# Per-parity completion semaphores for the accumulating output adds of the expert tiles, with lighter ordering among the last adds

A Trainium2 kernel in raw Bass, reviewed for correctness before it was run.

## The reference

~~~python
import numpy as np
import jax
import jax.numpy as jnp
def _softmax(x, axis=-1):
    return jax.nn.softmax(x, axis=axis)
def _gelu(x):
    return jax.nn.gelu(x, approximate=True)
def _silu(x):
    return jax.nn.silu(x)
def _sigmoid(x):
    return jax.nn.sigmoid(x)
def _layernorm(x, axis=-1, eps=1e-05):
    m = jnp.mean(x, axis=axis, keepdims=True)
    v = jnp.var(x, axis=axis, keepdims=True)
    return (x - m) / jnp.sqrt(v + eps)
def _scatter_add(tgt, idx, src, axis=0):
    return tgt.at[idx].add(src)
def _segment_sum(src, seg, n):
    return jax.ops.segment_sum(src, seg, n)
kernel_name = 'mk_decoder_preln_d1_seqx_r4_9ad3fe'
def setup_inputs(seed: int=0):
    np.random.seed(seed)
    _w = jnp.asarray
    def _rec_inputs():
        import jax
        import jax.numpy as jnp
        _rk = jax.random.key(seed)
        x = -0.0003929 + 0.9999 * jax.random.normal(jax.random.fold_in(_rk, 1), (16, 128, 256), jnp.float32)
        _lenS = 128 - jax.random.randint(jax.random.fold_in(_rk, 7), (16,), 0, max(1, 128 // 4) + 1, jnp.int32)
        _lenS2 = 128 - jax.random.randint(jax.random.fold_in(_rk, 8), (16,), 0, max(1, 128 // 4) + 1, jnp.int32)
        _ctx_1024P = jax.random.normal(jax.random.fold_in(_rk, 11), (16, 16, 256), jnp.float32)
        _ctx_1024c = jax.random.dirichlet(jax.random.fold_in(_rk, 511), 0.3 * jnp.ones((16,), jnp.float32), (16, 128))
        _ctx_1024t = jnp.einsum('bsk,bkd->bsd', _ctx_1024c, _ctx_1024P)
        _ctx_1024t = _ctx_1024t * jax.lax.rsqrt(jnp.mean(jnp.square(_ctx_1024t)) + 1e-12) * 0.953939
        ctx_1024 = 2.81802e-05 + 1.00001 * (_ctx_1024t + 0.3 * jax.random.normal(jax.random.fold_in(_rk, 611), (16, 128, 256), jnp.float32))
        return (x, ctx_1024)
    x, ctx_1024 = _rec_inputs()
    def _L0_attn_setup():
        import jax, jax.numpy as jnp
        import numpy as np
        B, T, C = (2, 512, 256)
        H, L = (16, 72)
        D_HEAD = C // H
        key = jax.random.key(seed)
        ks = jax.random.split(key, 7)
        s = 0.02
        return {'x': jax.random.normal(ks[0], (B, T, C), dtype=jnp.float32), 'latent_w': jax.random.normal(ks[1], (C, L), dtype=jnp.float32) * s, 'latent_b': jax.random.normal(ks[2], (L,), dtype=jnp.float32) * s, 'Wd_w': jax.random.normal(ks[3], (H, C, L), dtype=jnp.float32) * s, 'Wd_b': jax.random.normal(ks[4], (H, L), dtype=jnp.float32) * s, 'out_w': jax.random.normal(ks[5], (H * L, C), dtype=jnp.float32) * s, 'out_b': jax.random.normal(ks[6], (C,), dtype=jnp.float32) * s}
    _L0_attn_all = _L0_attn_setup()
    _L0_attn_in = {k: v for k, v in _L0_attn_all.items() if k in ('latent_w', 'latent_b', 'Wd_w', 'Wd_b', 'out_w', 'out_b')}
    del _L0_attn_all
    def _L0_xattn_setup():
        import jax, jax.numpy as jnp
        import numpy as np
        B_SZ, T_LEN, C_DIM = (4, 1024, 256)
        def _wkv_scan(ek, v, ew):
            def step(carry, xt):
                A, Bd = carry
                ekt, vt = xt
                out = (A, Bd)
                A2 = ew * A + ekt * vt
                B2 = ew * Bd + ekt
                return ((A2, B2), out)
            init = (jnp.zeros_like(ek[:, 0]), jnp.zeros_like(ek[:, 0]))
            xs = (jnp.moveaxis(ek, 1, 0), jnp.moveaxis(v, 1, 0))
            _, (A, Bd) = jax.lax.scan(step, init, xs)
            return (jnp.moveaxis(A, 0, 1), jnp.moveaxis(Bd, 0, 1))
        def _birwkv(r, k, v, w, u):
            wc = w.reshape(-1)
            uc = u.reshape(-1)
            ew = jnp.exp(wc)
            ek = jnp.exp(k)
            Af, Bf = _wkv_scan(ek, v, ew)
            Ab, Bb = _wkv_scan(ek[:, ::-1], v[:, ::-1], ew)
            Ab = Ab[:, ::-1]
            Bb = Bb[:, ::-1]
            cur = jnp.exp(uc + k)
            wkv = (Af + Ab + cur * v) / (Bf + Bb + cur)
            return jax.nn.sigmoid(r) * wkv
        key = jax.random.key(seed)
        k1, k2, k3, k4, k5 = jax.random.split(key, 5)
        r = jax.random.normal(k1, (B_SZ, T_LEN, C_DIM), dtype=jnp.float32)
        k = jax.random.normal(k2, (B_SZ, T_LEN, C_DIM), dtype=jnp.float32)
        v = jax.random.normal(k3, (B_SZ, T_LEN, C_DIM), dtype=jnp.float32)
        w = -(0.3 + jax.random.uniform(k4, (1, 1, C_DIM), dtype=jnp.float32))
        u = jax.random.normal(k5, (1, 1, C_DIM), dtype=jnp.float32) * 0.1
        return {'r': r, 'k': k, 'v': v, 'w': w, 'u': u}
    _L0_xattn_all = _L0_xattn_setup()
    _L0_xattn_in = {k: v for k, v in _L0_xattn_all.items() if k in ('w', 'u')}
    del _L0_xattn_all
    def _L0_ffn_setup():
        import jax, jax.numpy as jnp
        import numpy as np
        JITTER_EPS = 0.01
        NEG_INF = -jnp.inf
        def sparsemixer_eval(scores, jitter_eps):
            m1 = jnp.max(scores, axis=-1, keepdims=True)
            ind1 = jnp.argmax(scores, axis=-1)
            factor1 = jnp.maximum(jnp.abs(scores), m1)
            mask1 = jax.lax.stop_gradient((m1 - scores) / factor1 > 2.0 * jitter_eps)
            gates1 = jax.nn.softmax(jnp.where(mask1, NEG_INF, scores), axis=-1)
            mult1 = jnp.take_along_axis(gates1, ind1[:, None], axis=-1)[:, 0]
            E = scores.shape[-1]
            onehot1 = ind1[:, None] == jnp.arange(E)[None, :]
            masked_scores = jnp.where(onehot1, NEG_INF, scores)
            m2 = jnp.max(masked_scores, axis=-1, keepdims=True)
            ind2 = jnp.argmax(masked_scores, axis=-1)
            factor2 = jnp.maximum(jnp.abs(scores), m2)
            mask2 = jax.lax.stop_gradient((m2 - scores) / factor2 > 2.0 * jitter_eps)
            gates2 = jax.nn.softmax(jnp.where(mask2, NEG_INF, masked_scores), axis=-1)
            mult2 = jnp.take_along_axis(gates2, ind2[:, None], axis=-1)[:, 0]
            multiplier = jnp.stack([mult1, mult2], axis=-1)
            selected = jnp.stack([ind1, ind2], axis=-1)
            return (multiplier, selected)
        key = jax.random.key(seed)
        k0, k1, k2, k3, k4 = jax.random.split(key, 5)
        B, S, H, F, E = (2, 256, 256, 512, 8)
        scale = 0.02
        return {'hidden_states': jax.random.normal(k0, (B, S, H), dtype=jnp.float32), 'router_w': jax.random.normal(k1, (E, H), dtype=jnp.float32) * scale, 'w_gate': jax.random.normal(k2, (E, F, H), dtype=jnp.float32) * scale, 'w_up': jax.random.normal(k3, (E, F, H), dtype=jnp.float32) * scale, 'w_down': jax.random.normal(k4, (E, H, F), dtype=jnp.float32) * scale}
    _L0_ffn_all = _L0_ffn_setup()
    _L0_ffn_in = {k: v for k, v in _L0_ffn_all.items() if k in ('router_w', 'w_gate', 'w_up', 'w_down')}
    del _L0_ffn_all
    return {'x': x, 'ctx_1024': ctx_1024, 'L0_attn_latent_w': _L0_attn_in['latent_w'], 'L0_attn_latent_b': _L0_attn_in['latent_b'], 'L0_attn_Wd_w': _L0_attn_in['Wd_w'], 'L0_attn_Wd_b': _L0_attn_in['Wd_b'], 'L0_attn_out_w': _L0_attn_in['out_w'], 'L0_attn_out_b': _L0_attn_in['out_b'], 'L0_xattn_w': _L0_xattn_in['w'], 'L0_xattn_u': _L0_xattn_in['u'], 'L0_ffn_router_w': _L0_ffn_in['router_w'], 'L0_ffn_w_gate': _L0_ffn_in['w_gate'], 'L0_ffn_w_up': _L0_ffn_in['w_up'], 'L0_ffn_w_down': _L0_ffn_in['w_down']}
def reference(x, ctx_1024, L0_attn_latent_w, L0_attn_latent_b, L0_attn_Wd_w, L0_attn_Wd_b, L0_attn_out_w, L0_attn_out_b, L0_xattn_w, L0_xattn_u, L0_ffn_router_w, L0_ffn_w_gate, L0_ffn_w_up, L0_ffn_w_down):
    import jax
    import jax.numpy as jnp
    def _L0_attn_ref(x, latent_w, latent_b, Wd_w, Wd_b, out_w, out_b):
        import jax, jax.numpy as jnp
        import numpy as np
        B, T, C = (2, 512, 256)
        H, L = (16, 72)
        D_HEAD = C // H
        b, t, c = x.shape
        h = Wd_w.shape[0]
        d_head = c // h
        Wdkv = x @ latent_w + latent_b
        q = jnp.einsum('btc,hcl->bhtl', x, Wd_w) + Wd_b[None, :, None, :]
        scores = jnp.einsum('bhtl,bsl->bhts', q, Wdkv) / jnp.asarray(np.sqrt(d_head), dtype=x.dtype)
        causal = jnp.tril(jnp.ones((t, t), dtype=bool))
        scores = jnp.where(causal[None, None, :, :], scores, -jnp.inf)
        attn = jax.nn.softmax(scores, axis=-1)
        y = jnp.einsum('bhts,bsl->bhtl', attn, Wdkv)
        z = jnp.transpose(y, (0, 2, 1, 3)).reshape(b, t, h * Wdkv.shape[-1])
        return z @ out_w + out_b
    def _L0_xattn_ref(r, k, v, w, u):
        import jax, jax.numpy as jnp
        import numpy as np
        B_SZ, T_LEN, C_DIM = (4, 1024, 256)
        def _wkv_scan(ek, v, ew):
            def step(carry, xt):
                A, Bd = carry
                ekt, vt = xt
                out = (A, Bd)
                A2 = ew * A + ekt * vt
                B2 = ew * Bd + ekt
                return ((A2, B2), out)
            init = (jnp.zeros_like(ek[:, 0]), jnp.zeros_like(ek[:, 0]))
            xs = (jnp.moveaxis(ek, 1, 0), jnp.moveaxis(v, 1, 0))
            _, (A, Bd) = jax.lax.scan(step, init, xs)
            return (jnp.moveaxis(A, 0, 1), jnp.moveaxis(Bd, 0, 1))
        def _birwkv(r, k, v, w, u):
            wc = w.reshape(-1)
            uc = u.reshape(-1)
            ew = jnp.exp(wc)
            ek = jnp.exp(k)
            Af, Bf = _wkv_scan(ek, v, ew)
            Ab, Bb = _wkv_scan(ek[:, ::-1], v[:, ::-1], ew)
            Ab = Ab[:, ::-1]
            Bb = Bb[:, ::-1]
            cur = jnp.exp(uc + k)
            wkv = (Af + Ab + cur * v) / (Bf + Bb + cur)
            return jax.nn.sigmoid(r) * wkv
        return _birwkv(r, k, v, w, u)
    def _L0_ffn_ref(hidden_states, router_w, w_gate, w_up, w_down):
        import jax, jax.numpy as jnp
        import numpy as np
        JITTER_EPS = 0.01
        NEG_INF = -jnp.inf
        def sparsemixer_eval(scores, jitter_eps):
            m1 = jnp.max(scores, axis=-1, keepdims=True)
            ind1 = jnp.argmax(scores, axis=-1)
            factor1 = jnp.maximum(jnp.abs(scores), m1)
            mask1 = jax.lax.stop_gradient((m1 - scores) / factor1 > 2.0 * jitter_eps)
            gates1 = jax.nn.softmax(jnp.where(mask1, NEG_INF, scores), axis=-1)
            mult1 = jnp.take_along_axis(gates1, ind1[:, None], axis=-1)[:, 0]
            E = scores.shape[-1]
            onehot1 = ind1[:, None] == jnp.arange(E)[None, :]
            masked_scores = jnp.where(onehot1, NEG_INF, scores)
            m2 = jnp.max(masked_scores, axis=-1, keepdims=True)
            ind2 = jnp.argmax(masked_scores, axis=-1)
            factor2 = jnp.maximum(jnp.abs(scores), m2)
            mask2 = jax.lax.stop_gradient((m2 - scores) / factor2 > 2.0 * jitter_eps)
            gates2 = jax.nn.softmax(jnp.where(mask2, NEG_INF, masked_scores), axis=-1)
            mult2 = jnp.take_along_axis(gates2, ind2[:, None], axis=-1)[:, 0]
            multiplier = jnp.stack([mult1, mult2], axis=-1)
            selected = jnp.stack([ind1, ind2], axis=-1)
            return (multiplier, selected)
        B, S, H = hidden_states.shape
        E = router_w.shape[0]
        x = hidden_states.reshape(-1, H)
        T = x.shape[0]
        logits = x @ router_w.T
        routing_weights, selected = sparsemixer_eval(logits, JITTER_EPS)
        tok = jnp.arange(T)
        dense_w = jnp.zeros((T, E), dtype=x.dtype)
        dense_w = dense_w.at[tok, selected[:, 0]].add(routing_weights[:, 0])
        dense_w = dense_w.at[tok, selected[:, 1]].add(routing_weights[:, 1])
        out = jnp.zeros_like(x)
        for e in range(E):
            h = jax.nn.silu(x @ w_gate[e].T) * (x @ w_up[e].T)
            out = out + dense_w[:, e:e + 1] * (h @ w_down[e].T)
        return out.reshape(B, S, H)
    x = x + _L0_attn_ref(_layernorm(x, axis=-1), L0_attn_latent_w, L0_attn_latent_b, L0_attn_Wd_w, L0_attn_Wd_b, L0_attn_out_w, L0_attn_out_b)
    x = x + _L0_xattn_ref(_layernorm(x, axis=-1), ctx_1024, ctx_1024, L0_xattn_w, L0_xattn_u)
    x = x + _L0_ffn_ref(_layernorm(x, axis=-1), L0_ffn_router_w, L0_ffn_w_gate, L0_ffn_w_up, L0_ffn_w_down)
    return x
_drawn_inputs = setup_inputs
def setup_inputs(seed=0):
    import zlib
    import numpy as np
    out = dict(_drawn_inputs(seed))
    spreads = {}
    factors = {'L0_attn_latent_b': 4.628,
     'L0_attn_Wd_w': 5.832,
     'L0_attn_Wd_b': 64.0,
     'L0_attn_out_b': 2.86,
     'L0_xattn_u': 8.0}
    for name, (base, spread) in spreads.items():
        noise = np.random.default_rng([zlib.crc32(name.encode()), seed]).standard_normal(out[name].shape)
        drawn = base * np.exp(spread * noise) if base else spread * noise
        out[name] = jnp.asarray(drawn.astype(out[name].dtype))
    for name, factor in factors.items():
        out[name] = (out[name] * factor).astype(out[name].dtype)
    return out
~~~

## The kernel before

This version passed the check below.

Parts that the change does not touch are left out, as marked.

~~~python
import numpy as np
import concourse.bass as bass
from concourse import mybir
from contextlib import ExitStack
B, T, C = 16, 128, 256
H, L = 16, 72
NE, F = 8, 512
GB = 4
NG = B // GB
NU = NG * 16
EPS = 1e-5
TN = B * T
TW = 256
CAP = TN + TW
HW = 128
NT = (2 * TN + NE * (TW - 1)) // TW
NBIG = 2 * TN // TW
NREST = NT - NBIG
PHASES = [-(-(2 * (TN * 3 // 4) - NE * (TW - 1)) // TW), NT]
NX = 4
NQ = L // 8
NB = 2
NK = B // NB
PAIRED = 5
UNITS = ([(k, NB * k + i, hq) for k in range(PAIRED) for hq in range(4) for i in range(NB)]
         + [(k, NB * k + i, hq) for k in range(PAIRED, NK) for i in range(NB) for hq in range(4)])
PER = 4 * NB
PARTS_Q = ((0, 2), (2, 4), (4, 6), (6, 8), (8, 9))
PARTS_O = ((0, 3), (3, 5), (5, 7), (7, 9))
def packing(n):
    return (n // NB, NB) if n < PER * PAIRED else (4 * PAIRED + n - PER * PAIRED, 1)
def packed_upto(b):
    return 1 + max(packing(n)[0] for n, u in enumerate(UNITS) if u[1] == b)
ZTWO = 4 * PAIRED
def z_home(n):
    z, nb = packing(n)
    if nb == NB:
        return z % 2, None, z // 2
    return (z - ZTWO) % 4 // 2, (z - ZTWO) % 2, (z - ZTWO) // 4
def last_of(g):
    return 4 * GB * (g + 1)
def phase(j):
    return sum(j >= z for z in PHASES)
def parts_of(j):
    return 2 if j < NBIG else 1
def parts_before(j):
    return sum(parts_of(i) for i in range(max(j, 0)))
def unit(j, n=0):
    return 2 * j + n if j < NBIG else 2 * NBIG + j - NBIG
def gathered(j):
    return sum(parts_of(i) for i in range(j % NX, j + 1, NX))
STEPS = """
bn.1.0.0.0 ctx.0 bn.1.0.0.2 agg.1.0.0.4 rs.1.0.0.4 nmb.1.0.0.4 xn.1.0.0.0 split xn.1.0.0.2 tx.1.0.0.4.0 tx.1.0.0.4.1 consts kt.0 bn.1.1.0.0
    bn.1.1.0.2 q.0.0 q.0.1 q.0.2 q.0.3 q.0.4 va.0 vb.0 w1.0.0 agg.1.1.0.4
S.0
S.1 rs.1.1.0.4 nmb.1.1.0.4 w2.0.0 N.0 xn.1.1.0.0 N.1 xn.1.1.0.2 w3.0.0 w6.0.0
S.2 T.0 w4.0.0 w5.0.0 tx.1.1.0.4.0 w1.0.1 N.2 q.1.0
S.3 w7.0.0 ctx.1 q.1.1 Y.0 tx.1.1.0.4.1 T.1
S.4 q.1.2 w8.0.0.0 w2.0.1 q.1.3 Y.1 N.3 T.2 w3.0.1 w4.0.1
S.5 q.1.4 w5.0.1 N.4 Y.2 N.5 T.3
S.6 w8.0.0.1 w8.0.0.2 Y.3 w8.0.0.3 xb.2 xb.3 xb.0 T.4 w1.1.0
S.7 T.5 wa.0.0 Y.4
S.8 N.6 N.7 q.2.0 wb.0.0
S.9 T.6 bn.1.2.0.0 w6.0.1 Y.5 w7.0.1 w8.0.1.0 q.2.1 bn.1.2.0.2
S.10 kt.1 T.7 Y.6 q.2.2 N.8 w2.1.0 w3.1.0 Y.7 T.8 N.9 agg.1.2.0.4 rs.1.2.0.4
S.11 va.1 bn.1.3.0.0 ctx.2 vb.1 bn.1.3.0.2
S.12 Y.8 N.10 N.11 w4.1.0 w5.1.0 T.9 agg.1.3.0.4 xb.1 rs.1.3.0.4 w8.0.1.1 w8.0.1.2 w1.1.1 q.2.3 Y.9 N.12 T.10
S.13 w8.0.1.3 wa.0.1
S.14 O.0.0 T.11 Y.10 q.2.4 N.13 wb.0.1 w6.1.0
S.15 O.0.1 T.12 Y.11 w7.1.0 w8.1.0.0 N.14 N.15 Y.12 w2.1.1 O.0.2 T.13
S.16 nmb.1.2.0.4 w3.1.1 w4.1.1 q.3.0 w5.1.1 Y.13 O.0.3 T.14
S.17 w8.1.0.1 q.3.1 N.16 Y.14 O.1.0 O.1.1 w8.1.0.2 w8.1.0.3 w1.2.0 wa.1.0 T.15
S.18 N.17
S.19 T.16 q.3.2 N.18 Y.15 O.1.2 Y.16 xn.1.2.0.0 xn.1.2.0.2 wb.1.0 w6.1.1 w7.1.1 add.0 T.17 w8.1.1.0 O.1.3 tx.1.2.0.4.0 q.3.3 N.19 w2.2.0 T.18
S.20 Y.17
S.21 w3.2.0 w4.2.0 N.20 ctx.3 N.21 tx.1.2.0.4.1 T.19
S.22 w5.2.0 Y.18 w1.2.1 w8.1.1.1 O.2.0 kt.2 q.3.4 N.22 T.20 Y.19 w8.1.1.2 w8.1.1.3
S.23 va.2 vb.2 O.2.1 T.21 Y.20 wa.1.1
S.24 q.4.0 wb.1.1 Y.21 T.22 O.2.2 xb.4 w6.2.0 N.23
S.25 w7.2.0 w8.2.0.0
S.26 q.4.1 xb.5 N.24 Y.22 w2.2.1 T.23 O.2.3 w3.2.1 O.3.0 O.3.1 O.3.2 O.3.3 w4.2.1 w5.2.1 N.25 N.26 add.1 T.24
S.27 Y.23 bn.2.0.0.0 bn.2.0.0.2 agg.2.0.0.4 rs.2.0.0.4 q.4.2 N.27 Y.24 w1.3.0 T.25 q.4.3 nr.0.0.4 sig.0.0.0 w8.2.0.1
# ... lines 83 to 137 left out
SYNC_STEPS = """
# ... lines 139 to 148 left out
TENSOR_STEPS = """
# ... lines 150 to 168 left out
VECTOR_STEPS = """
# ... lines 170 to 195 left out
SCALAR_STEPS = """
# ... lines 197 to 217 left out
GPSIMD_STEPS = """
# ... lines 219 to 230 left out
def schedule():
    order = steps_of(STEPS)
    def emit(*step):
        if step[1] < NT:
            order.append(step)
    def split_w(j, k):
        if j < NBIG:
            emit("sw", j, k)
            if j + 2 < NBIG:
                emit("lw", j + 2, k)
            elif j + 3 < NT:
                emit("lw", j + 3, k)
    def product(j, n):
# ... lines 244 to 249 left out
    for j in range(10, NBIG):
# ... lines 251 to 264 left out
        if j == NBIG - 1:
            for k in range(6):
                emit("lw", NBIG + 3 + k // 3, k % 3)
    for j in range(NBIG, NT):
        for name in ("ltk", "lxg"):
            emit(name, j + 3)
# ... lines 271 to 275 left out
        if j == NBIG:
            for k in range(6):
                emit("lw", NBIG + 5 + k // 3, k % 3)
    result(NT - 1)
    return order
class Waits:
# ... lines 282 to 287 left out
def build(nc, x, ctxin, lw, lb, wd, wdb, ow, owh, ob, xw, xu, rw, wf, out, xs, xd):
# ... lines 289 to 291 left out
    ALU = mybir.AluOpType
    ACT = mybir.ActivationFunctionType
    AX = mybir.AxisListType
    ORDER = schedule()
# ... lines 296 to 299 left out
    def xt_count(*s):
        return sum(z[0] == "tx" and z[1] == s[1] and place[z] <= place[s] for z in place)
    def nth(*s):
        return place[s]
    def before(name, at):
        return sum(s[0] == name for s in ORDER[:at])
    ctx = ExitStack()
    with ctx:
        def sb(name, shape, dt=fp32, stack=ctx):
            return stack.enter_context(nc.sbuf_tensor(name, shape, dt))
        def sem(name):
            return ctx.enter_context(nc.semaphore(name))
        X = sb("X", [128, B, C])
        XN = sb("XN", [128, GB, C])
        EX = sb("EX", [128, GB, C])
        WK = [sb(f"WK{i}", [128, GB, C]) for i in range(2)]
# ... lines 316 to 323 left out
        SL = sb("SL", [128, NG, 2, GB], i32)
        PI = sb("PI", [1, 2 * NT], i32)
        TKS = sb("TKS", [128, NG, 2, GB, 2])
        TK = sb("TK", [128, NT, 2, 2])
        cxa = sb("cxa", [128, 2048])
        cu2 = sb("cu2", [128, 1024])
        CX = cxa[:, 0:1024].rearrange("p (k b t) -> p k b t", k=2, b=GB)
# ... lines 331 to 334 left out
        KT = [sb(f"KT{i}", [L, 512], fp32, s1) for i in range(2)]
        V = [sb(f"V{i}", [128, GB, L], fp32, s1) for i in range(2)]
        qP = sb("qP", [128, NQ, 128 * NB], fp32, s1)
        qT = [sb(f"qT{i}", [L, H, 128 * NB], fp32, s1) for i in range(2)]
        EB = [sb(f"EB{i}", [128, 4, 128], fp32, s1) for i in range(3)]
        PT = [sb(f"PT{i}", [128, 512], fp32, s1) for i in range(2)]
        ZT = [sb(f"ZT{i}", [L, 4, 128 * NB], fp32, s1) for i in range(2)]
# ... lines 342 to 351 left out
        WS = [sb(f"WS{i}", [128, 3072], fp32, s2) for i in range(4)]
        s2.close()
        WF = [sb(f"WF{i}", [128, 2, 3072], f32r) for i in range(2)]
        WR = [arena[:, 0:3072], sb("WR1", [128, 3072])]
        XG = [cxa[:, 512 * i:512 * i + 512].rearrange("p (a c) -> p a c", a=2) for i in range(NX)]
        GT = [sb(f"GT{i}", [128, 2, 2, TW], f32r) for i in range(2)]
        SG = [sb(f"SG{i}", [128, 512]) for i in range(2)]
        HF = [sb(f"HF{i}", [128, 512]) for i in range(2)]
        HR = [sb(f"HR{i}", [128, 2, 4, TW], f32r) for i in range(2)]
        Y = [sb(f"Y{i}", [128, 2, C]) for i in range(2)]
        GS = [sb(f"GS{i}", [128, 2, HW]) for i in range(2)]
        HS = [sb(f"HS{i}", [128, 4, HW]) for i in range(2)]
        WL = [sb("WL", [128, 3072]), WR[0], WR[1], *WS]
        P = [ctx.enter_context(nc.psum_tensor(f"P{i}", [128, 512], fp32)) for i in range(6)]
        PO = ctx.enter_context(nc.psum_tensor("PO", [128, 2, 512], fp32))
        quarters = PO[:, :, :].rearrange("p a (h c) -> p (a h) c", h=2)
        QB, SB, PTB, YB, TR = P[0], [P[1], P[2]], P[3], P[4], P[5]
        GP, UP, TG = [P[0], P[1]], [P[2], P[3]], P[4]
# ... lines 370 to 382 left out
        NM = [piece(4) for _ in range(3)]
        SM = [piece(4) for _ in range(3)]
# ... lines 385 to 394 left out
        RUN = piece(NE)
        ecap = piece(NE)
        jio = piece(NT)
        big = piece(NT * NE).rearrange("p (j e) -> p j e", e=NE)
        big2 = piece(NT * NE).rearrange("p (j e) -> p j e", e=NE)
        pl = piece(16 * NE).rearrange("p (n e) -> p n e", e=NE)
        pj = piece(8 * NT).rearrange("p (n j) -> p n j", j=NT)
        nhalf = piece(4)
        N2 = 2 * NE
        NB2 = NBIG - PHASES[0]
        bigr = [piece(NT * N2).rearrange("p (j e) -> p j e", e=N2) for _ in range(2)]
        pr = piece(7 * N2).rearrange("p (n e) -> p n e", e=N2)
        rem, twos = piece(NE), piece(NE)
        scal = piece(2)
        pos, half = piece(NT), piece(NT)
        q4 = piece(4 * (NREST + 1)).rearrange("p (n i) -> p n i", i=NREST + 1)
        assert off[0] <= 2640
# ... lines 412 to 431 left out
        s_small, s_lw, s_wd, s_ow, s_ctx = sem("small_loaded"), sem("lw_loaded"), sem("wd_loaded"), sem("ow_loaded"), sem("ctx_loaded")
        s_fill = sem("padding_filled")
        s_cpool, s_cact, s_cdve = sem("pool_constants"), sem("act_constants"), sem("dve_constants")
        s_nhalf, s_zero, s_d0, s_padset, s_rowset = sem("power_set"), sem("arena_zeroed"), sem("d0_filled"), sem("padding_set"), sem("zero_row_set")
        s_vown, s_gown = sem("dve_own"), sem("pool_own")
        s_bn, s_ve, s_rstd, s_nmb, s_xn = sem("bn_done"), sem("var_ready"), sem("rstd_ready"), sem("shift_ready"), sem("xn_ready")
        s_tx, s_txhi, s_txlo, s_xt3 = sem("xn_transposed"), sem("xt_hi"), sem("xt_lo"), sem("xt3_ready")
        s_kt, s_kth = sem("keys"), sem("keys_ready")
        s_va, s_v = sem("values"), sem("values_ready")
        s_q, s_qp = sem("queries"), sem("queries_biased")
        s_qd = [sem(f"queries_by_head{i}") for i in range(2)]
        s_S, s_max, s_exp, s_rcp, s_prob = sem("scores"), sem("row_max"), sem("exps"), sem("row_rcp"), sem("probs")
        s_T, s_pt = sem("probs_transposed"), sem("pt_ready")
        s_Y, s_z = sem("mixed"), sem("zt_ready")
        s_zd = [sem(f"z_packed{i}") for i in range(2)]
        s_zh = [[sem(f"z_packed_half{i}{j}") for j in range(2)] for i in range(2)]
        s_owh = sem("ow_by_head_loaded")
        s_O, s_xb, s_add = sem("projected"), sem("x_biased"), sem("x1_added")
        s_wexp, s_evv, s_wcu, s_wcw = sem("ek"), sem("ekv"), sem("cur_k"), sem("cur_kv")
        s_scan, s_wsum, s_wrcp, s_wb, s_wk = sem("scans"), sem("wkv_sums"), sem("wkv_rcp"), sem("wkv_transposed"), sem("wkv_ready")
        s_nr, s_sig, s_ex, s_x2p, s_x2d = sem("half_rstd"), sem("gate"), sem("gated"), sem("x2_by_pool"), sem("x2_by_dve")
        s_lg, s_lgc, s_r2, s_rexp, s_rank, s_run, s_slot, s_wgt = (sem(n) for n in (
            "logits", "logits_copied", "choices", "gate_exps", "ranks", "run_counts", "slots", "weights"))
        s_pe_, s_pr = sem("plan_experts"), sem("plan_rows")
        s_xd = [sem(f"xd_stored{i}") for i in range(5)]
        s_sc = [sem(f"slots_scattered{i}") for i in range(NG)]
        s_out = [sem(f"x2_stored{i}") for i in range(5)]
        s_gtk, s_gw = [sem(f"first_tokens_loaded{i}") for i in range(3)], [sem(f"first_w_loaded{k}") for k in range(3)]
        s_tk = [sem(f"tokens_loaded{i}") for i in range(4)]
        s_wf = [[sem(f"w_loaded{i}_{k}") for k in range(3)] for i in range(2)]
        s_xg = [sem(f"rows_gathered{i}") for i in range(NX)]
        s_whi, s_wlo = [sem(f"w_hi{k}") for k in range(3)], [sem(f"w_lo{k}") for k in range(3)]
        s_tg, s_gthi, s_gtlo = sem("rows_transposed"), sem("gt_hi"), sem("gt_lo")
        s_up, s_silu, s_h, s_hrhi, s_hrlo = sem("gate_up"), sem("silu"), sem("hidden"), sem("hr_hi"), sem("hr_lo")
        s_dn, s_y, s_acc = sem("down"), sem("y_ready"), sem("y_added")
        s_ws = [[sem(f"rest_w_loaded{i}_{k}") for k in range(3)] for i in range(NREST)]
        s_gts = sem("rest_rows_copied")
        POOLC = {n: i + 1 for i, n in enumerate(("ident", "mask", "iota", "ut", "ones"))}
        IDX = len(POOLC) + NG + 4
        ACTC = {n: i + 1 for i, n in enumerate(("lw", "identr", "mask", "ut", "onem", "wd", "ew", "eu"))}
        DVEC = {n: i + 1 for i, n in enumerate(("lw", "wd", "wdb", "ios", "ecap", "jio", "halves", "run"))}
        N_SMALL = 6 * 16
        def xt_bank(kind, g, k):
            return PTB if (kind, g, k) == (1, 0, 1) else TR
        tr_free, last = {}, None
        tr2_free, last2 = {}, None
        xn_free, last_xn = {}, None
        sig_before = {}
        x2_count = {"p": 0, "d": 0}
        x2_at = {}
        for at, s in enumerate(ORDER):
            name, a = s[0], s[1:]
            if name == "wb":
                tr2_free[s] = last2
            if name in ("tx", "kt", "r3") or name == "va" or (name == "lg" and a[3] == 0):
                tr_free[s] = last
            if name == "tx" and xt_bank(a[0], a[1], a[4]) is TR:
                last = (s_txlo if a[0] == 1 else s_xt3, xt_count(*s))
            elif name == "kt":
                last = (s_kth, nth(*s))
            elif name == "vb":
                last = (s_v, nth(*s))
            elif name == "wb":
                last2 = (s_wk, nth(*s))
            elif name == "lgc":
                last = (s_lgc, nth(*s))
            elif name == "r3":
                last = (s_run, nth(*s))
            elif name == "x2":
# ... lines 501 to 514 left out
        def q_upto(g):
            return max(nth(*s) for s in ORDER if s[0] == "q" and s[1] // 2 == g)
        def sync_program(e):
            sp = Waits(e)
# ... lines 519 to 524 left out
            def load_ctx(g):
# ... lines 526 to 528 left out
                if g == 0:
# ... lines 530 to 533 left out
                    sp.wait_ge(s_rowset, 1)
                    e.dma_start(xd[TN:TN + 1, :], WK[0][0:1, 0, :]).then_inc(s_fill, 16)
                    x_load(2)
                    x_load(3)
# ... lines 538 to 543 left out
            def pack_z(n):
                k, b, hq = UNITS[n]
                z, nb = packing(n)
                if b < B - 1 and (nb == 1 or b % NB == NB - 1):
                    sp.wait_ge(s_z, n + 1)
                    sp.wait_ge(s_O, 4 * NB * (k - 1))
# ... lines 550 to 568 left out
            def load_rest_w(j, k):
# ... lines 570 to 577 left out
                else:
                    sp.wait_ge(s_dn, NBIG - 1 if r < 5 else NBIG)
                v = e.value_load(PI[0:1, j:j + 1], min_val=0, max_val=NE - 1)
                e.dma_start(WL[r][:, a:b], wf[bass.ds(v, 1), :, a:b].rearrange("a p n -> (a p) n")).then_inc(s_ws[r][k], 16)
# ... lines 582 to 593 left out
                    sp.wait_ge(s_wlo[k], j - 1)
                v = e.value_load(PI[0:1, j:j + 1], min_val=0, max_val=NE - 1)
                e.dma_start(WR[i][:, a:b], wf[bass.ds(v, 1), :, a:b].rearrange("a p n -> (a p) n")).then_inc(s_wf[i][k], 16)
            def load_tk(j):
                sp.wait_ge(s_pr, phase(j) + 1)
                for i in range(3 + phase(j)):
                    sp.wait_ge(s_sc[i], SCATTERS)
                sp.wait_ge(s_fill, 48)
                if j > 6:
                    sp.wait_ge(*tk_loaded(j - 4))
                v = e.value_load(PI[0:1, NT + j:NT + j + 1], min_val=0, max_val=NE * CAP - TW)
                if j < NBIG:
                    e.dma_start(TK[:, j, :, :], xs[bass.ds(v, TW), :].rearrange("(p a) c -> p a c", a=2)).then_inc(s_tk[j % 4], 16)
                else:
                    e.dma_start(TK[:, j, 0, :], xs[bass.ds(v, HW), :]).then_inc(s_tk[j % 4], 16)
            for name, *a in steps_of(SYNC_STEPS):
                if name == "ctx":
                    load_ctx(*a)
                elif name == "q":
                    queries_by_head(*a)
                elif name == "Y":
                    pack_z(*a)
                elif name == "owh":
                    load_ow_by_head()
                elif name == "out":
                    store_x2(*a)
                elif name == "xd":
                    store_xn(*a)
                elif name == "lw" and a[0] >= NBIG:
                    load_rest_w(*a)
                elif name == "lw":
                    load_w(*a)
                elif name == "ltk":
                    load_tk(*a)
            sp.wait_ge(s_acc, 16 * parts_before(NT))
            for i in range(NG):
                sp.wait_ge(s_sc[i], SCATTERS)
            for i in range(5):
                sp.wait_ge(s_out[i], 16)
                sp.wait_ge(s_xd[i], 16)
        def tensor_program(e):
            pe = Waits(e)
            def mm3(o, lt, rt_, start, stop, skip=False):
                for n, (a, b) in enumerate(((0, 0), (0, 1), (1, 0))):
                    r = e.matmul(o, lt(a), rt_(b), start=start and n == 0, stop=stop and n == 2, skip_group_check=skip)
                return r
            def tr_wait(*s):
                if tr_free[s]:
                    pe.wait_ge(*tr_free[s])
            def tr2_wait(*s):
                if tr2_free[s]:
                    pe.wait_ge(*tr2_free[s])
            def transpose_xn(kind, g, b0, nb, k):
                pe.wait_ge(s_xn, 2 * nth("xn", kind, g, b0, nb - 2))
                pe.wait_ge(s_cpool, POOLC["ident"])
                bank = xt_bank(kind, g, k)
                if bank is TR:
                    tr_wait("tx", kind, g, b0, nb, k)
                for b in range(b0, b0 + nb):
                    p = e.transpose(bank[:, 128 * b:128 * b + 128], XN[:, b, 128 * k:128 * k + 128], ident[:, :])
                p.then_inc(s_tx, 1)
            def keys(g):
                xnT = xnTs[g % 2]
                pe.wait_ge(s_txlo, xt_count("tx", 1, g, 0, GB, 1))
                pe.wait_ge(s_cact, ACTC["lw"])
                pe.wait_ge(s_cdve, DVEC["lw"])
                tr_wait("kt", g)
                for k in range(2):
                    p = mm3(TR[0:L, :], lambda a: Lw[:, a, k, :], lambda a: xnT[:, a, k, :], k == 0, k == 1)
# ... lines 663 to 683 left out
            def scores(n):
# ... lines 685 to 688 left out
                pe.wait_ge(s_exp, 4 * (n - 1))
                e.matmul(S[:, :], identr[:, :], maskr[:, :, :].rearrange("p a b -> p (a b)"), start=True, stop=False, skip_group_check=True)
                pe.wait_ge(s_qd[k % 2], q_loaded(k))
                pe.wait_ge(s_kth, nth("kt", g))
                for j in range(4):
                    p = e.matmul(S[:, 128 * j:128 * j + 128], qT[k % 2][:, 4 * hq + j, c:c + 128], KT[g % 2][:, r:r + 128],
                                 start=False, stop=True, skip_group_check=True)
                p.then_inc(s_S, 1)
            def transpose_probs(n):
# ... lines 698 to 749 left out
            def ranks(g, b0, nb):
                pe.wait_ge(s_r2, nth("r2", g, b0, nb))
                pe.wait_ge(s_cact, ACTC["onem"])
                tr_wait("r3", g, b0, nb)
                e.matmul(TR[:, 0:NE * nb], Utr[:, :], Mr[:, 0:nb, :].rearrange("p b e -> p (b e)"), start=True, stop=False, skip_group_check=True)
                for b in range(1, nb + 1):
                    for b_ in range(b):
                        z = b == nb and b_ == b - 1
                        p = e.matmul(TR[:, NE * b:NE * b + NE], onem[:, :], Mr[:, b_, :], start=False, stop=z, skip_group_check=True)
                p.then_inc(s_rank, 1)
            def transpose_rows(j):
# ... lines 761 to 765 left out
                else:
                    pe.wait_ge(s_z, NU)
                m = parts_of(j)
                for k in range(2):
                    for a in range(m):
# ... lines 771 to 804 left out
            def rest_down(j):
                dn = WL[j - NBIG][:, 2048:3072].rearrange("p (f d) -> p f d", f=4)
                pe.wait_ge(s_ws[j - NBIG][2], 16)
                pe.wait_ge(s_h, unit(j) + 1)
                pe.wait_ge(s_y, parts_before(j - 1))
                for fc in range(4):
                    p = e.matmul(PO[:, j % 2, 0:C], HS[j % 2][:, fc, :], dn[:, fc, :], start=fc == 0, stop=fc == 3)
                p.then_inc(s_dn, 1)
            def down(j):
                dn = WF[j % 2][:, :, 2048:3072].rearrange("p a (f d) -> p a f d", f=4)
                O = PO[:, j % 2, :]
                pe.wait_ge(s_wlo[2], j + 1)
                pe.wait_ge(s_hrlo, 2 * j + 2)
                pe.wait_ge(s_y, 2 * (j - 1))
                if j < 2:
                    pe.wait_ge(s_add, total["add"])
                for a_ in range(2):
                    for fc in range(4):
                        p = mm3(O[:, C * a_:C * a_ + C], lambda a: HR[j % 2][:, a, fc, 128 * a_:128 * a_ + 128], lambda a: dn[:, a, fc, :], fc == 0, fc == 3)
                p.then_inc(s_dn, 1)
            for name, *a in steps_of(TENSOR_STEPS):
                if name == "tx":
# ... lines 827 to 837 left out
                elif name == "Y":
                    mix(*a)
                elif name == "O" and a[0] == B - 1:
                    project_by_head(*a)
                elif name == "O":
# ... lines 843 to 849 left out
                elif name == "tg":
                    transpose_rows(*a)
                elif name == "up" and a[0] >= NBIG:
                    rest_gate_up(a[0])
                elif name == "up":
                    gate_up(*a)
                elif name == "dn" and a[0] >= NBIG:
                    rest_down(*a)
                elif name == "dn":
                    down(*a)
        def scalar_program(e):
            ac = Waits(e)
# ... lines 862 to 945 left out
            def wkv_out(g, k):
                ac.wait_ge(s_wb, nth("wb", g, k))
                ac.wait_ge(s_fill, 48)
                if g >= 2:
                    ac.wait_ge(s_ex, nth(*[s for s in ORDER if s[0] == "x2" and s[1] == g - 2][-1]))
                e.activation(WK[g % 2][:, :, 128 * k:128 * k + 128], trv, ACT.Copy, scale=0.5).then_inc(s_wk, 1)
            def gate(g, b0, b):
# ... lines 953 to 965 left out
            def w_hi(j, k):
                i, (a, b) = j % 2, PARTS[k]
                if j == 0:
                    ac.wait_ge(s_gw[k], 16)
                else:
                    ac.wait_ge(s_wf[i][k], 16 * (j // 2 + i))
                if j == 0:
                    ac.wait_ge(s_q, total["q"])
                elif j == 1:
                    ac.wait_ge(s_Y, NU)
                elif k == 2:
                    ac.wait_ge(s_dn, j - 1)
                else:
                    ac.wait_ge(s_up, 4 * (j - 1))
                e.activation(WF[i][:, 0, a:b], WR[i][:, a:b], ACT.Copy).then_inc(s_whi[k], 1)
            def rows_hi(j):
                ac.wait_ge(s_tg, j + 1)
                ac.wait_ge(s_up, 2 * unit(j - 1))
                if j >= NBIG:
                    e.activation(GS[j % 2][:, :, :], TG[:, 0:C].rearrange("p (k t) -> p k t", k=2), ACT.Copy).then_inc(s_gts, 1)
                    return
                e.activation(GT[j % 2][:, 0, :, :], TG[:, :].rearrange("p (k t) -> p k t", k=2), ACT.Copy).then_inc(s_gthi, 1)
            def silu(j, n):
                u = unit(j, n)
                ac.wait_ge(s_up, 2 * u + 1)
                ac.wait_ge(s_h, u - 1)
                e.activation(SG[u % 2][:, :], GP[u % 2][:, :], ACT.Silu).then_inc(s_silu, 1)
            def hidden_hi(j, n):
                ac.wait_ge(s_h, 2 * j + n + 1)
                ac.wait_ge(s_dn, j - 1)
                if j < 2:
                    ac.wait_ge(s_O, 4 * B)
                e.activation(HR[j % 2][:, 0, 2 * n:2 * n + 2, :], HF[n][:, :].rearrange("p (f t) -> p f t", f=2), ACT.Copy).then_inc(s_hrhi, 1)
            def weigh(j):
                ac.wait_ge(s_dn, j + 1)
                ac.wait_ge(*tk_loaded(j))
                if j > 1:
                    ac.wait_ge(s_acc, 16 * parts_before(j - 1))
                for a_ in range(parts_of(j)):
                    e.activation(Y[j % 2][:, a_, :], PO[:, j % 2, C * a_:C * a_ + C], ACT.Copy, scale=TK[:, j, a_, 1:2]).then_inc(s_y, 1)
            for name, *a in steps_of(SCALAR_STEPS):
                if name == "consts":
                    constants()
                elif name == "xn":
                    normalise(*a)
                elif name == "tx":
                    xt_hi(*a)
                elif name == "kt":
                    copy_keys(*a)
                elif name == "q":
                    copy_queries(*a)
                elif name == "S":
                    exps(*a)
                elif name == "T":
                    copy_probs(*a)
                elif name == "w1":
                    ctx_exp(*a)
                elif name == "w2":
                    ctx_cur(*a)
                elif name == "w4":
                    ctx_cur_v(*a)
                elif name == "wb":
                    wkv_out(*a)
                elif name == "sig":
                    gate(*a)
                elif name == "r2":
                    gate_exps(*a)
                elif name == "sw":
                    w_hi(*a)
                elif name == "tg":
                    rows_hi(*a)
                elif name == "si":
# ... lines 1038 to 1042 left out
        def vector_program(e):
# ... lines 1044 to 1168 left out
            def views(nb):
                OH, S2, E2, FD, KE, PR = (rt[:, 2 * i:2 * i + 2, 0:nb, :] for i in (2, 3, 4, 5, 0, 1))
                rd = rt[:, 13].rearrange("p b e -> p (b e)").rearrange("p (n c b) -> p n c b", n=4, c=2)
                M, I, Z, SF = (rd[:, i, :, 0:nb] for i in range(4))
# ... lines 1173 to 1249 left out
            def plan_rows():
# ... lines 1251 to 1258 left out
                done(e.tensor_tensor(rs, rs, tmp, ALU.add))
                e.tensor_copy(PI[0:1, NT:NT + n], rs).then_inc(s_pr, 1)
            pairs_odds, tops, bases, ones = (pr[0:1, n, :] for n in range(4))
            by_kind = lambda a: a.rearrange("p (c e) -> p c e", c=2)
            n2 = NT - PHASES[0]
            at, at_half = pos[0:1, 0:n2], half[0:1, 0:n2]
            ent, rows, unused, move = (pj[0:1, n, 0:n2] for n in range(1, 5))
# ... lines 1266 to 1279 left out
            def last_tiles():
# ... lines 1281 to 1299 left out
                done(e.tensor_tensor(rows, rows, ent, ALU.add))
                e.tensor_copy(PI[0:1, PHASES[0]:NT], rows).then_inc(s_pe_, 1)
            def last_rows():
                cmp, sel = bigr[0][0:1, 0:n2, :], bigr[1][0:1, 0:n2, :]
# ... lines 1304 to 1316 left out
                done(e.tensor_tensor(rows, rows, move, ALU.add))
                e.tensor_copy(PI[0:1, NT + PHASES[0]:2 * NT], rows).then_inc(s_pr, 1)
            def w_lo(j, k):
                i, (a, b) = j % 2, PARTS[k]
# ... lines 1321 to 1330 left out
            def rest_hidden(j):
                u = unit(j)
                ve_.wait_ge(s_silu, u + 1)
                ve_.wait_ge(s_up, 2 * u + 2)
                ve_.wait_ge(s_dn, j - 1)
                e.tensor_tensor(HS[j % 2][:, :, :].rearrange("p f t -> p (f t)"), SG[u % 2][:, :], UP[u % 2][:, :], ALU.mult).then_inc(s_h, 1)
            def hidden(j, n):
# ... lines 1338 to 1346 left out
            for s in steps_of(VECTOR_STEPS):
# ... lines 1348 to 1390 left out
                elif name == "rw":
                    weights(*a)
                elif name == "p1" and a[0]:
                    last_counts()
                elif name == "p2" and a[0]:
                    last_tiles()
                elif name == "p3" and a[0]:
                    last_rows()
                elif name == "p1":
# ... lines 1400 to 1406 left out
                elif name == "tg":
                    rows_lo(*a)
                elif name == "hd" and a[0] >= NBIG:
                    rest_hidden(a[0])
                elif name == "hd":
# ... lines 1412 to 1414 left out
        def gpsimd_program(e):
# ... lines 1416 to 1435 left out
            e.iota(pl[:, 0, :].bitcast(i32), pattern=[[CAP, NE]], base=0, channel_multiplier=0).then_inc(s_cpool, 1)
            e.iota(pj[:, 0, :].bitcast(i32), pattern=[[1, NT]], base=0, channel_multiplier=0).then_inc(s_cpool, 1)
            e.iota(q4[:, 0, :].bitcast(i32), pattern=[[1, (NREST + 1) // 2], [0, 2]], base=0, channel_multiplier=0).then_inc(s_cpool, 1)
            e.iota(q4[:, 1, :].bitcast(i32), pattern=[[0, (NREST + 1) // 2], [1, 2]], base=0, channel_multiplier=0).then_inc(s_cpool, 1)
            e.memset(EX[:, 3, 0:144], 0.0).then_inc(s_padset, 1)
            po.wait_ge(s_padset, 1)
            e.memset(pad[:, :, 0:1].bitcast(i32), TN).then_inc(s_padset, 1)
            e.memset(WK[0][0:1, 0, :], 0.0).then_inc(s_rowset, 1)
            def zero_arena():
# ... lines 1445 to 1486 left out
            def add_x2(g, b0, b, quick):
                if not quick:
                    xb = X[:, GB * g + b:GB * g + b + 2, :]
                    po.wait_ge(s_ex, nth("x2", g, b0, b, quick))
# ... lines 1491 to 1499 left out
                                         TKS[:, g, c, b, :], None).then_inc(s_sc[g], 16)
            def gather_rows(j):
                i = j % NX
                po.wait_ge(*tk_loaded(j))
                for d in range(5 if phase(j) else 3):
                    po.wait_ge(s_xd[d], 16)
                po.wait_ge(s_fill, 48)
                po.wait_ge(s_wb, total["wb"])
                po.wait_ge(s_wsum, 5 * total["wa"])
                if j >= NX:
                    po.wait_ge(s_tg, j - NX + 1)
                for a_ in range(parts_of(j)):
                    e.indirect_dma_start(XG[i][:, a_, :], None, xd[0:(TN * 3 // 4, TN + 1)[phase(j)], :],
                                         bass.IndirectOffsetOnAxis(ap=TK[:, j, a_, 0:1].bitcast(i32), axis=0)).then_inc(s_xg[i], 16)
            def load_first_w(j, k):
                a, b = PARTS[k]
                po.wait_ge(s_pe_, 1)
                po.wait_ge(s_wb, total["wb"])
                po.wait_ge(s_scan, 4 * total["w5"])
                po.wait_ge(s_wsum, 5 * total["wa"])
                v = e.value_load(PI[0:1, j:j + 1], min_val=0, max_val=NE - 1)
                e.dma_start(WR[0][:, a:b], wf[bass.ds(v, 1), :, a:b].rearrange("a p n -> (a p) n")).then_inc(s_gw[k], 16)
            def load_first_tk(j):
                po.wait_ge(s_pr, 1)
                for i in range(3):
                    po.wait_ge(s_sc[i], SCATTERS)
                po.wait_ge(s_fill, 48)
                v = e.value_load(PI[0:1, NT + j:NT + j + 1], min_val=0, max_val=NE * CAP - TW)
                e.dma_start(TK[:, j, :, :], xs[bass.ds(v, TW), :].rearrange("(p a) c -> p a c", a=2)).then_inc(s_gtk[j], 16)
            def add_out(j):
                po.wait_ge(s_y, parts_before(j + 1))
                for d in range(5):
                    if d < 3 or ORDER.index(("out", NG - 1, 2 * (d - 3), 2)) < ORDER.index(("ao", j)):
                        po.wait_ge(s_out[d], 16)
                po.wait_ge(s_acc, 16 * parts_before(j))
                for a_ in range(parts_of(j)):
                    e.indirect_dma_start(outr, bass.IndirectOffsetOnAxis(ap=TK[:, j, a_, 0:1].bitcast(i32), axis=0), Y[j % 2][:, a_, :], None,
                                         bounds_check=TN - 1, oob_is_err=False, compute_op=ALU.add).then_inc(s_acc, 16)
            zeroed = False
            for s in steps_of(GPSIMD_STEPS):
                name, a = s[0], s[1:]
                if name == "q" and not zeroed:
                    zero_arena()
                    zeroed = True
                if name == "rs":
                    rstd(*a)
                elif name == "N":
                    probs(*a)
                elif name == "xb":
                    add_bias(*a)
                elif name == "w6":
                    add_den(*a, nth(*s))
                elif name == "w7":
                    add_num(*a, nth(*s))
                elif name == "wa":
                    wkv(*a, nth(*s))
                elif name == "x2":
                    add_x2(*a)
                elif name == "r4":
                    scatter_slots(*a)
                elif name == "gw":
                    load_first_w(*a)
                elif name == "gtk":
                    load_first_tk(*a)
                elif name == "lxg":
                    gather_rows(*a)
                elif name == "ao":
                    add_out(*a)
        PARTS = ((0, 1024), (1024, 2048), (2048, 3072))
        SCATTERS = 16 * 2 * GB
        block = ctx.enter_context(nc.Block())
        @block.sync
# ... lines 1572 to 1605 left out
def kernel(**inputs):
    import concourse.bacc as bacc
    from concourse.bass_utils import run_bass_kernel_spmd as run
    nc = bacc.Bacc("TRN2", target_bir_lowering=False, num_devices=1)
    arrays = _lay(inputs)
    args = {n: nc.dram_tensor(n, a.shape, mybir.dt.from_np(a.dtype), kind="ExternalInput").ap() for n, a in arrays.items()}
    out = nc.dram_tensor("out", (B, T, C), mybir.dt.float32, kind="ExternalOutput").ap()
    xs = nc.dram_tensor("xs", (NE * CAP, 2), mybir.dt.float32, kind="Internal").ap()
    xd = nc.dram_tensor("xd", (TN + 1, C), mybir.dt.float32, kind="Internal").ap()
# ... lines 1615 to 1618 left out
~~~

## The change

The single semaphore that counts finished output adds becomes a pair, one for even tiles and one for odd tiles, with `par(j)` counting the parts of earlier tiles of the same parity. `weigh(j)` then waits only for the add that last read its own `Y[j % 2]` buffer. `add_out(j)` waits on both parities up to tile 19, and tiles 20 to 22 are issued without those waits so that their fixed DMA latency overlaps. The sync engine's closing wait is rewritten to cover both semaphores.

~~~diff
--- before.py
+++ after.py
@@ -44,8 +44,10 @@
 def parts_of(j):
     return 2 if j < NBIG else 1
 def parts_before(j):
     return sum(parts_of(i) for i in range(max(j, 0)))
+def par(j):
+    return sum(parts_of(i) for i in range(j - 2, -1, -2))
 def unit(j, n=0):
     return 2 * j + n if j < NBIG else 2 * NBIG + j - NBIG
 def gathered(j):
     return sum(parts_of(i) for i in range(j % NX, j + 1, NX))
@@ -462,9 +464,9 @@
         s_xg = [sem(f"rows_gathered{i}") for i in range(NX)]
         s_whi, s_wlo = [sem(f"w_hi{k}") for k in range(3)], [sem(f"w_lo{k}") for k in range(3)]
         s_tg, s_gthi, s_gtlo = sem("rows_transposed"), sem("gt_hi"), sem("gt_lo")
         s_up, s_silu, s_h, s_hrhi, s_hrlo = sem("gate_up"), sem("silu"), sem("hidden"), sem("hr_hi"), sem("hr_lo")
-        s_dn, s_y, s_acc = sem("down"), sem("y_ready"), sem("y_added")
+        s_dn, s_y, s_acc = sem("down"), sem("y_ready"), [sem("y_added_even"), sem("y_added_odd")]
         s_ws = [[sem(f"rest_w_loaded{i}_{k}") for k in range(3)] for i in range(NREST)]
         s_gts = sem("rest_rows_copied")
         POOLC = {n: i + 1 for i, n in enumerate(("ident", "mask", "iota", "ut", "ones"))}
         IDX = len(POOLC) + NG + 4
@@ -624,9 +626,10 @@
                 elif name == "lw":
                     load_w(*a)
                 elif name == "ltk":
                     load_tk(*a)
-            sp.wait_ge(s_acc, 16 * parts_before(NT))
+            for i in range(2):
+                sp.wait_ge(s_acc[i], 16 * par(NT + i))
             for i in range(NG):
                 sp.wait_ge(s_sc[i], SCATTERS)
             for i in range(5):
                 sp.wait_ge(s_out[i], 16)
@@ -999,9 +1002,9 @@
             def weigh(j):
                 ac.wait_ge(s_dn, j + 1)
                 ac.wait_ge(*tk_loaded(j))
                 if j > 1:
-                    ac.wait_ge(s_acc, 16 * parts_before(j - 1))
+                    ac.wait_ge(s_acc[j % 2], 16 * par(j))
                 for a_ in range(parts_of(j)):
                     e.activation(Y[j % 2][:, a_, :], PO[:, j % 2, C * a_:C * a_ + C], ACT.Copy, scale=TK[:, j, a_, 1:2]).then_inc(s_y, 1)
             for name, *a in steps_of(SCALAR_STEPS):
                 if name == "consts":
@@ -1530,12 +1533,15 @@
                 po.wait_ge(s_y, parts_before(j + 1))
                 for d in range(5):
                     if d < 3 or ORDER.index(("out", NG - 1, 2 * (d - 3), 2)) < ORDER.index(("ao", j)):
                         po.wait_ge(s_out[d], 16)
-                po.wait_ge(s_acc, 16 * parts_before(j))
+                if j > 1 and j not in (20, 21, 22):
+                    po.wait_ge(s_acc[j % 2], 16 * par(j))
+                if j > 0 and j not in (20, 21, 22):
+                    po.wait_ge(s_acc[1 - j % 2], 16 * par(j + 1))
                 for a_ in range(parts_of(j)):
                     e.indirect_dma_start(outr, bass.IndirectOffsetOnAxis(ap=TK[:, j, a_, 0:1].bitcast(i32), axis=0), Y[j % 2][:, a_, :], None,
-                                         bounds_check=TN - 1, oob_is_err=False, compute_op=ALU.add).then_inc(s_acc, 16)
+                                         bounds_check=TN - 1, oob_is_err=False, compute_op=ALU.add).then_inc(s_acc[j % 2], 16)
             zeroed = False
             for s in steps_of(GPSIMD_STEPS):
                 name, a = s[0], s[1:]
                 if name == "q" and not zeroed:
~~~

## The check

The check is the build for the chip, then a run in the instruction-level simulator with its race detector on. The run must end, and the outputs must be finite and agree with the reference within bounds. The ways it can end:

A. it passes
B. a data race: two accesses to the same memory (SBUF, PSUM or DRAM) that nothing orders, a PSUM bank conflict among them
C. a semaphore race: a wait that different increments can meet, or an increment or clear that is not ordered with a wait and can change what the wait sees
D. deadlock or hang: instructions wait on each other for ever, whether the build finds the cycle, the simulator stops, or the run times out
E. NaN or inf turns up in an output or on the way
F. wrong values: finite, but they differ from the reference by more than the check allows
G. a read of memory that was never written or still holds another tile's data, or an access out of bounds
H. the build refuses the kernel: no space, an operand or instruction that the hardware rules do not allow, or a check of the builder such as low-precision accumulation
I. the chip stops the program with an error

## The review, before the run

**Sizes.** `NT = (4096 + 8*255)//256 = 6136//256 = 23` and `NBIG = 16`. Tiles 0–15 have two parts and tiles 16–22 have one. There are 39 parts in all, and the old closing wait was 16·39 = 624.

**Increments.** `add_out(j)` runs once per tile and increments `s_acc[j % 2]` by 16 for each part.
- Even tiles 0, 2, …, 14 give 16 parts, and 16, 18, 20, 22 give 4. That is 20 parts, so `s_acc[0]` ends at 320.
- Odd tiles 1, 3, …, 15 give 16 parts, and 17, 19, 21 give 3. That is 19 parts, so `s_acc[1]` ends at 304.

**Waits in `weigh(j)`.** `par(j)` sums j-2, j-4, …, which has the parity of `s_acc[j % 2]`. The value is exactly what tiles up to j-2 produce. Tile j's own increments come only after `s_y`, so no later increment can meet this wait early. Reuse of `Y[j % 2]` is safe.

**Waits in `add_out(j)`.** `s_acc[j % 2]` against `par(j)` and `s_acc[1 - j % 2]` against `par(j + 1)` are both paired correctly. For j = 5, `par(6)` sums tiles 4, 2, 0, which are the even ones. The guards `j > 1` and `j > 0` drop only zero-valued waits. Through tile 19 the order equals the old one.

**Closing wait on sync.** The code is `for i in range(2): sp.wait_ge(s_acc[i], 16 * par(NT + i))`.
- For i = 0, `par(23)` is `range(21, -1, -2)`, tiles 21, 19, …, 1. These are odd tiles, 19 parts, value 304, yet the wait is on the even semaphore. It passes once tile 20 has landed and does not cover tile 22.
- For i = 1, `par(24)` is `range(22, -1, -2)`, tiles 22, 20, …, 0. These are even tiles, 20 parts, value 320, yet the wait is on the odd semaphore, whose final value is 304.

`NT` is odd, so `par(NT + i)` has the parity opposite to i. Nothing else increments `s_acc[1]`. The sync program therefore waits for 320 on a semaphore that stops at 304, and the block never ends. With an even `NT` the line would have been right. `Waits` cannot hide it, because the sync engine has not waited on that semaphore before.

**Tiles 20–22 without add waits.** `add_out(20)` still follows `s_y`. `weigh(20)` had waited for even tiles through 18, so only tile 19's add can be in flight beside it. The same argument leaves the pairs (20, 21) and (21, 22). These are accumulating DMAs into `out`. The Trainium skill's page "DMA: Bandwidth & Descriptors" says an accumulate reads its destination and writes later, so an overlapping add can be lost.

A token sits in two experts' tiles, so a shared row is possible if these tiles hold tokens. Eight experts with random remainders need about 36 halves: 32 in the big tiles and about 4 in the rest. Tiles 20–22 are then probably padding with index `TN`, which `bounds_check=TN - 1` drops. That depends on the data. It is the only rival that could be reported before the hang.

**Checked and safe.**
- The two parts of one big tile already ran unordered in the passing version, with one expert and distinct rows.
- No other use of `s_acc` as a scalar remains in the shown code.
- Shapes, PSUM banks, dtypes and numerics are untouched.
- The change adds one semaphore. The visible ones number under the 256 on the core, of which some are reserved.

The closing wait deserves the least trust. Its arithmetic leaves no way out.

A 2%, B 5%, C 2%, D 88%, E 0%, F 1%, G 0%, H 1%, I 1%.

Forecast: D

## The result

The version deadlocked.

~~~text
DeadlockException: Deadlock detected!
simulate(): machine quiescent with 5 timeline(s) still parked — deadlock:
  core 0 I-1851: parked on SemWait { wait: SyncWait { sync_type: semaphore, id: 231, ant_name: Some("y_added_odd"), wait_mode: sem_ge_imm, wait_value: Some(320), wait_reg: None }, receive_overhead_ns: 0 }
  core 0 I-8924: parked on SemWait { wait: SyncWait { sync_type: semaphore, id: 97, ant_name: Some("barrier_Pool_Activation_PE_DVE_SP_release"), wait_mode: sem_ge_imm, wait_value: Some(1), wait_reg: None }, receive_overhead_ns: 4 }
  core 0 I-8926: parked on SemWait { wait: SyncWait { sync_type: semaphore, id: 97, ant_name: Some("barrier_Pool_Activation_PE_DVE_SP_release"), wait_mode: sem_ge_imm, wait_value: Some(1), wait_reg: None }, receive_overhead_ns: 12 }
  core 0 I-8928: parked on SemWait { wait: SyncWait { sync_type: semaphore, id: 97, ant_name: Some("barrier_Pool_Activation_PE_DVE_SP_release"), wait_mode: sem_ge_imm, wait_value: Some(1), wait_reg: None }, receive_overhead_ns: 11 }
  core 0 I-8932: parked on SemWait { wait: SyncWait { sync_type: semaphore, id: 96, ant_name: Some("barrier_Pool_Activation_PE_DVE_SP_gather"), wait_mode: sem_ge_imm, wait_value: Some(4), wait_reg: None }, receive_overhead_ns: 8 }
  Core 0: SP is stuck at I-1851 (EventSemaphore, just after kernel.py:583): y_added_odd (Sem231) is 304 and must be >= 320. Everything found on this core that adds to it has run; PL I-8913 (DMACopy, kernel.py:1542) is the last in program order.
  Core 0: PE is stuck at I-8926 (EventSemaphore, just after kernel.py:814): barrier_Pool_Activation_PE_DVE_SP_release (Sem97) is 0 and must be >= 1. PL I-8933 (EventSemaphore) would add 4, but comes 1 instruction after I-8932, where PL is stuck.
  Core 0: PL is stuck at I-8932 (EventSemaphore, just after kernel.py:1542): barrier_Pool_Activation_PE_DVE_SP_gather (Sem96) is 3 and must be >= 4. SP I-8929 (Drain) would add 1, but comes 6 instructions after I-1851, where SP is stuck.
  Core 0: ACT is stuck at I-8924 (EventSemaphore, just after kernel.py:1008): barrier_Pool_Activation_PE_DVE_SP_release (Sem97) is 0 and must be >= 1. PL I-8933 (EventSemaphore) would add 4, but comes 1 instruction after I-8932, where PL is stuck.
  Core 0: DVE is stuck at I-8928 (EventSemaphore, just after kernel.py:1339): barrier_Pool_Activation_PE_DVE_SP_release (Sem97) is 0 and must be >= 1. PL I-8933 (EventSemaphore) would add 4, but comes 1 instruction after I-8932, where PL is stuck.
~~~

## The repair

A later version passed the same check. Against the failing version:

~~~diff
--- before.py
+++ after.py
@@ -622,19 +622,19 @@
                 elif name == "xd":
                     store_xn(*a)
                 elif name == "lw" and a[0] >= NBIG:
                     load_rest_w(*a)
                 elif name == "lw":
                     load_w(*a)
                 elif name == "ltk":
                     load_tk(*a)
             for i in range(2):
-                sp.wait_ge(s_acc[i], 16 * par(NT + i))
+                sp.wait_ge(s_acc[(NT + i) % 2], 16 * par(NT + i))
             for i in range(NG):
                 sp.wait_ge(s_sc[i], SCATTERS)
             for i in range(5):
                 sp.wait_ge(s_out[i], 16)
                 sp.wait_ge(s_xd[i], 16)
         def tensor_program(e):
             pe = Waits(e)
             def mm3(o, lt, rt_, start, stop, skip=False):
                 for n, (a, b) in enumerate(((0, 0), (0, 1), (1, 0))):
~~~

## Why

The fault is in the closing wait of the sync program: `for i in range(2): sp.wait_ge(s_acc[i], 16 * par(NT + i))`. The value and the semaphore belong to opposite parities.

**What each side counts.** `par(j)` sums `parts_of(i)` for j-2, j-4, and so on, so it counts tiles of j's own parity. `add_out(j)` increments `s_acc[j % 2]` by 16 for each part. The semaphore that goes with `par(j)` is therefore `s_acc[j % 2]`.

**The numbers.** `NT` is (4096 + 2040)//256 = 23 and `NBIG` is 16. Tiles 0 to 15 have two parts each, and tiles 16 to 22 have one.
- Even tiles: 8·2 + 4 = 20 parts, so `s_acc[0]` ends at 320.
- Odd tiles: 8·2 + 3 = 19 parts, so `s_acc[1]` ends at 304.
- `par(23)` runs over tiles 21, 19, …, 1 and gives 19. With i = 0 the wait is `s_acc[0]` ≥ 304, which can be met.
- `par(24)` runs over tiles 22, 20, …, 0 and gives 20. With i = 1 the wait is `s_acc[1]` ≥ 320, and 304 is all that semaphore ever gets.

**Waiter and holder.** The waiter is the sync engine, after its loop over `SYNC_STEPS`. The only increments of the odd semaphore are on the Pool queue, in `add_out`. They are not blocked: the tool says "y_added_odd (Sem231) is 304 and must be >= 320. Everything found on this core that adds to it has run". So there is no cycle around this semaphore; the wait simply asks for more than is ever sent.

The rest follows from it. SP's Drain comes 6 instructions after I-1851, so the Pool's barrier gather stops at 3 of 4. The Pool's release comes 1 instruction after that gather, so PE, ACT and DVE stay parked on it.

**A second defect in the same line.** The even wait of 304 is one part short of 320, so it does not cover the last even tile, 22. Whether it could do harm by itself was not seen, because the run stopped at the odd wait.

**The repair.** It changes one line, to `sp.wait_ge(s_acc[(NT + i) % 2], 16 * par(NT + i))`. With `NT` odd this is `s_acc[1]` ≥ 304 and then `s_acc[0]` ≥ 320, the exact final totals. It cures the fault: every wait can now be met, and all adds are again covered before the kernel ends. Swapping the two semaphores also removes the shortfall on tile 22.

**What had no part in it.** The repair leaves `weigh`, `add_out`, `par` and the exemption of tiles 20, 21 and 22 as they were, and that version passed. The exemption therefore did not cause the deadlock, and the check raised nothing about it.

**What is not settled.** Whether the adds of tiles 20 to 22 can touch a shared row of `out` under other inputs is not shown by the pass; if two in flight do, an addition can be lost on a chip. An even `NT` would have made the original line correct; that is also not run.

## On a chip

It would hang on a chip as well: the wait for 320 is on a semaphore whose increments in the code total 304, so the sync engine never reaches the end of its program and the execution would time out (not run). This rests on the arithmetic of the code and on the Trainium skill's page "Debugging Trainium Hangs", which lists unsatisfiable semaphore waits as a usual cause of hangs.

## The review in hindsight

The review was right, in cause and in letter. The deciding step was to work out `NT` and then expand `par(23)` and `par(24)` tile by tile, ending in "The sync program therefore waits for 320 on a semaphore that stops at 304". The tool printed the same two numbers.

Checking the `weigh` and `add_out` pairs separately mattered, because those are correct and could have lent credit to the closing line. The review also saw that the even wait of 304 "does not cover tile 22".

It kept the unwaited adds of tiles 20 to 22 as a rival that might be reported first. The run reported no race before the deadlock, and the repaired version passed with that code unchanged. The statement that `Waits` cannot hide the wait was reasoned from the semaphore being new to the sync engine, and the run bears it out.

## What to carry to other kernels

When one counting semaphore is split by parity or slot, compute the final value of each new semaphore from its increments and compare it with every wait, the closing waits above all. An index formula that is right inside the loop can name the wrong semaphore at the end, when the total trip count is odd. Derive the semaphore index and the wait value from the same expression, as the repair does with `(NT + i) % 2` and `par(NT + i)`. When the two totals differ, a swapped pair of closing waits has two faults at once: one wait that can never be met, and one that is met too early. When they are equal, the swap does not show.
